# A change to a kernel

A Trainium2 kernel in Tile for eight cores. Each change is traced through the code before it is run; then its result is given, and at the end why.

## The inputs

From the reference program:

~~~python
kernel_name = 'mk_xattn_ffn_d1_seqx_r4_9c85bd'
~~~

The reference program's inputs, by name, type and shape, before any split over the cores:

~~~text
x: bfloat16 [8, 512, 256]
ctx_1024: bfloat16 [8, 512, 256]
L0_xattn_Wq: bfloat16 [256, 256]
L0_xattn_Wkv: bfloat16 [256, 512]
L0_xattn_Wo: bfloat16 [256, 256]
L0_xattn_rel_bias: bfloat16 [32, 16]
L0_ffn_gate_weight: bfloat16 [32, 256]
L0_ffn_e_score_correction_bias: bfloat16 [32]
L0_ffn_experts_gate_up: bfloat16 [32, 256, 256]
L0_ffn_experts_down: bfloat16 [32, 256, 128]
L0_ffn_shared_gate_w: bfloat16 [256, 256]
L0_ffn_shared_up_w: bfloat16 [256, 256]
L0_ffn_shared_down_w: bfloat16 [256, 256]
~~~

## The kernel

This version passes the check below. Lines that stand in the diff are not repeated here, as marked.

~~~python
# ... lines 1 to 12 stand in the diff
    return {"x": (ax, None, None), "ctx_1024": (ax, None, None)}
def _bucket(rel):
    rel = np.asarray(rel)
    b = (rel > 0).astype(np.int64) * 16
    a = np.abs(rel)
    af = np.maximum(a, 1).astype(np.float32)
# ... lines 19 to 49 stand in the diff
    wq_d, wkv_d, wo_d, rb_d = ins["L0_xattn_Wq"], ins["L0_xattn_Wkv"], ins["L0_xattn_Wo"], ins["L0_xattn_rel_bias"]
# ... lines 51 to 323 stand in the diff
~~~

## The check

Each version is built for the chip and then run in the instruction-level simulator with its race detector on. The run must end, and the outputs must be finite and agree with the reference within bounds. A version can fail by a data race, a semaphore race, a deadlock, NaN or inf, wrong values, a read of memory that it has not written, or a refusal by the build. The simulator fills memory that was never written with NaN and refuses most reads of bytes that still belong to an earlier tile. Tile gives a tile its slot at its first write; tiles of one tag take their slots in the order in which the code first writes them, while other ready work may be reordered; a deadlock over slots is found when the kernel is built.

## Change 1, to the kernel above

~~~diff
--- before.py
+++ after.py
@@ -1,12 +1,15 @@
 import numpy as np
 import ml_dtypes
+from contextlib import ExitStack
 from concourse import bass, mybir
 from concourse.libnrt import PhysicalAddress, get_dma_mask_from_physical, logical_to_physical_core_id
 BF = mybir.dt.bfloat16
+F16 = mybir.dt.float16
 F32 = mybir.dt.float32
 ALU = mybir.AluOpType
 ACT = mybir.ActivationFunctionType
 AX = mybir.AxisListType
+ENG = mybir.EngineType
 NH, D, E, NE = 16, 16, 256, 32
 def input_shard_spec():
     ax = ("core_a", "core_b", "hbm")
@@ -19,31 +22,18 @@
     large = 8 + (np.log(af / np.float32(8)).astype(np.float32) / np.float32(np.log(16.0)) * np.float32(8)).astype(np.int32)
     large = np.minimum(large, 15)
     return b + np.where(a < 8, a, large)
-def _consts():
-    c = np.zeros((32, 512 * 4 + 128), np.float32)
+def _const_bucket():
+    c = np.zeros((32, 512), np.float32)
     i = np.arange(511)
-    bk = _bucket(255 - i)
-    c[bk, i] = 1.0
-    blk = np.arange(512) // 128
-    for s in range(2):
-        for r in range(4):
-            m = 4 * s + r
-            c[m, 512:1024] = (blk - r >= 2) if s == 0 else (r - blk >= 2)
-            mm = np.zeros((16, 32), np.float32)
-            mm[:, 16 + r] = 1.0
-            c[m, 1024:1536] = mm.reshape(-1)
-    for r in range(4):
-        c[r, 1536:2048] = blk == r
-        mm = np.zeros((4, 32), np.float32)
-        mm[:, 16 + r] = 1.0
-        c[r, 2048:2176] = mm.reshape(-1)
+    c[_bucket(255 - i), i] = 1.0
     return c.astype(ml_dtypes.bfloat16)
-def _consts128():
-    ident = np.eye(128, dtype=np.float32)
-    sel = np.zeros((128, 128), np.float32)
-    for j in range(4):
-        sel[32 * j + 16, 32 * j:32 * j + 32] = 1.0
-    return np.concatenate([ident, sel, ident[::-1]], 1).astype(ml_dtypes.bfloat16)
+def _const_flip():
+    return np.eye(128, dtype=np.float32)[::-1].astype(ml_dtypes.bfloat16)
+def _const_ident():
+    return np.eye(128, dtype=np.float32).astype(np.float16)
+def _const_mask():
+    p = np.arange(128)
+    return np.stack([(p % 32) < 16, (p % 32) >= 16], 1).astype(np.float32)
 def kernel(tc, ins, outs):
     nc = tc.nc
     x_d, ctx_d, out_d = ins["x"], ins["ctx_1024"], outs[0]
@@ -51,273 +41,397 @@
     gate_d, gb_d = ins["L0_ffn_gate_weight"], ins["L0_ffn_e_score_correction_bias"]
     egu_d, ed_d = ins["L0_ffn_experts_gate_up"], ins["L0_ffn_experts_down"]
     sg_d, su_d, sd_d = ins["L0_ffn_shared_gate_w"], ins["L0_ffn_shared_up_w"], ins["L0_ffn_shared_down_w"]
-    cst_d = nc.inline_tensor(_consts(), name="cst32")
-    cst128_d = nc.inline_tensor(_consts128(), name="cst128")
-    from contextlib import ExitStack
+    cb_d = nc.inline_tensor(_const_bucket(), name="c_bucket")
+    cf_d = nc.inline_tensor(_const_flip(), name="c_flip")
+    ci_d = nc.inline_tensor(_const_ident(), name="c_ident")
+    cm_d = nc.inline_tensor(_const_mask(), name="c_mask")
     with ExitStack() as st:
         cp = st.enter_context(tc.sbuf_pool(name="cp", bufs=1))
         dp = st.enter_context(tc.tile_pool(name="dp", bufs=1, space=bass.MemoryType.DRAM))
         wk = st.enter_context(tc.sbuf_pool(name="wk", bufs=3))
+        psm = st.enter_context(tc.psum_pool(name="psm", bufs=2))
+        zz = cp.tile([128, 512], BF, name="zz")
+        nc.vector.memset(zz[:], 0.0)
         xt = cp.tile([128, 4, E], BF, name="xt")
-        nc.sync.dma_start(out=xt[:], in_=x_d[:].rearrange("b (t p) h -> p (b t) h", p=128))
-        ctxT = cp.tile([128, 2, 512], BF, name="ctxT")
         ctx = cp.tile([128, 4, E], BF, name="ctx")
-        nc.sync.dma_start(out=ctx[:], in_=ctx_d[:].rearrange("b (t p) h -> p (b t) h", p=128))
-        cst = cp.tile([32, 2176], BF, name="cst")
-        nc.scalar.dma_start(out=cst[:], in_=cst_d[:])
-        c128 = cp.tile([128, 384], BF, name="c128")
-        nc.gpsimd.dma_start(out=c128[:], in_=cst128_d[:])
-        ident, sel, flip = c128[:, 0:128], c128[:, 128:256], c128[:, 256:384]
+        xv = x_d[:].rearrange("b (t p) h -> p (b t) h", p=128)
+        cb = cp.tile([32, 512], BF, name="cb")
         rb = cp.tile([32, 16], BF, name="rb")
-        nc.scalar.dma_start(out=rb[:], in_=rb_d[:])
-        rb8 = cp.tile([8, 16], BF, name="rb8")
-        nc.gpsimd.dma_start(out=rb8[0:4, :], in_=rb_d[31:32, :].broadcast_to([4, 16]))
-        nc.gpsimd.dma_start(out=rb8[4:8, :], in_=rb_d[15:16, :].broadcast_to([4, 16]))
+        flip = cp.tile([128, 128], BF, name="flip")
+        ident = cp.tile([128, 128], F16, name="ident")
+        msk = cp.tile([128, 2], F32, name="msk")
         wkv = cp.tile([128, 2, 512], BF, name="wkv")
+        wq = cp.tile([128, 2, 256], BF, name="wq")
+        wo = cp.tile([128, 2, 256], BF, name="wo")
+        gbB = cp.tile([128, 32], BF, name="gbB")
+        bfar = cp.tile([128, 2, 2, 2], BF, name="bfar")
+        nc.sync.dma_start(out=xt[:, 0:2, :], in_=xv[:, 0:2, :])
+        nc.scalar.dma_start(out=ctx[:], in_=ctx_d[:].rearrange("b (t p) h -> p (b t) h", p=128))
+        nc.gpsimd.dma_start(out=flip[:], in_=cf_d[:])
+        nc.sync.dma_start(out=ident[:], in_=ci_d[:])
         nc.scalar.dma_start(out=wkv[:], in_=wkv_d[:].rearrange("(c p) n -> p c n", p=128))
-        wq = cp.tile([128, 2, 256], BF, name="wq")
-        nc.scalar.dma_start(out=wq[:], in_=wq_d[:].rearrange("(c p) n -> p c n", p=128))
-        wop = cp.tile([128, 4, 256], BF, name="wop")
-        nc.gpsimd.memset(wop[:], 0.0)
-        wo_v = wo_d[:].rearrange("(g j d) n -> j d g n", j=4, d=16)
-        for j in range(4):
-            nc.gpsimd.dma_start(out=wop[32 * j:32 * j + 16, :, :], in_=wo_v[j])
-        gbB = cp.tile([128, 32], BF, name="gbB")
+        nc.gpsimd.dma_start(out=rb[:], in_=rb_d[:])
+        nc.sync.dma_start(out=wq[:], in_=wq_d[:].rearrange("(c p) n -> p c n", p=128))
+        nc.gpsimd.dma_start(out=cb[:], in_=cb_d[:])
+        nc.scalar.dma_start(out=msk[:], in_=cm_d[:])
+        nc.sync.dma_start(out=xt[:, 2:4, :], in_=xv[:, 2:4, :])
+        for side, row in ((0, 15), (1, 31)):
+            for m in range(4):
+                nc.gpsimd.dma_start(out=bfar[32 * m:32 * m + 1, :, :, side],
+                                    in_=rb_d[row:row + 1, :].rearrange("o (c m s) -> o m c s", c=2, m=4)[:, m])
+        nc.gpsimd.dma_start(out=wo[:], in_=wo_d[:].rearrange("(c p) n -> p c n", p=128))
         nc.gpsimd.dma_start(out=gbB[:], in_=gb_d[:].unsqueeze(0).broadcast_to([128, 32]))
         gT = cp.tile([128, 2, 32], BF, name="gT")
-        nc.sync.dma_start_transpose(out=gT[:], in_=gate_d[:])
-        wqp = cp.tile([128, 2, 16, 32], BF, name="wqp")
-        wkp = cp.tile([128, 2, 16, 32], BF, name="wkp")
-        nc.vector.memset(wqp[:], 0.0)
-        nc.vector.memset(wkp[:], 0.0)
-        for c in range(2):
-            nc.vector.tensor_copy(wkp[:, c, :, 0:16], wkv[:, c, 0:256].rearrange("p (h d) -> p h d", d=16))
-            nc.vector.tensor_copy(wqp[:, c, :, 0:16], wq[:, c, :].rearrange("p (h d) -> p h d", d=16))
-        ak = cp.tile([8, 16, 32], BF, name="ak")
-        nc.vector.tensor_tensor(ak[:], cst[0:8, 1024:1536].rearrange("p (h c) -> p h c", c=32),
-                                rb8[:].unsqueeze(2).broadcast_to([8, 16, 32]), ALU.mult)
-        nh = cp.tile([128, 1], F32, name="nh")
-        nc.vector.memset(nh[:], -0.5)
         sgT = cp.tile([128, 2, 256], BF, name="sgT")
         suT = cp.tile([128, 2, 256], BF, name="suT")
         sdT = cp.tile([128, 2, 256], BF, name="sdT")
         wgu = [cp.tile([128, 2, 1024], BF, name=f"wgu{i}") for i in range(8)]
         wd = [cp.tile([128, 1, 1024], BF, name=f"wd{i}") for i in range(8)]
+        nc.sync.dma_start_transpose(out=gT[:], in_=gate_d[:])
         nc.sync.dma_start_transpose(out=sgT[:], in_=sg_d[:])
         nc.sync.dma_start_transpose(out=suT[:], in_=su_d[:])
         nc.sync.dma_start_transpose(out=sdT[:], in_=sd_d[:])
         for i in range(8):
             nc.sync.dma_start_transpose(out=wgu[i][:], in_=egu_d[4 * i:4 * i + 4].rearrange("e i h -> (e i) h"))
             nc.sync.dma_start_transpose(out=wd[i][:], in_=ed_d[4 * i:4 * i + 4].rearrange("e h i -> (e h) i"))
-        xn = cp.tile([128, 4, E], BF, name="xn")
-        xnT = cp.tile([128, 2, 512], BF, name="xnT")
-        qT = cp.tile([128, 4, 512], BF, name="qT")
-        kT = cp.tile([128, 4, 512], BF, name="kT")
-        va = cp.tile([128, 4, 16, 32], BF, name="va")
-        T = cp.tile([128, 16, 384], BF, name="T")
-        attnT = cp.tile([128, 4, 512], BF, name="attnT")
-        x2 = cp.tile([128, 4, E], F32, name="x2")
-        nc.gpsimd.memset(va[:, :, :, 16:32], 0.0)
-        nc.gpsimd.memset(va[:, :, :, 16:17], 1.0)
-        def ln_stats(src, t):
-            s6 = wk.tile([128, 6], F32, name="s6")
-            nc.vector.bn_stats(s6[:], src)
-            mv = wk.tile([128, 2], F32, name="mv")
-            nc.vector.bn_aggr(mv[:], s6[:])
-            rs = wk.tile([128, 1], F32, name="rs")
-            nc.vector.tensor_scalar(rs[:], mv[:, 1:2], 1e-5, None, ALU.add)
-            rs2 = wk.tile([128, 1], F32, name="rs2")
-            nc.gpsimd.tensor_tensor(rs2[:], rs[:], nh[:], ALU.pow)
-            rs = rs2
+        nh = cp.tile([128, 2], F32, name="nh")
+        nc.vector.memset(nh[:], -0.5)
+        one1 = cp.tile([128, 256], BF, name="one1")
+        nc.vector.memset(one1[:], 1.0)
+        onesS = cp.tile([128, 2, 32], BF, name="onesS")
+        nc.gpsimd.memset(onesS[:], 0.0)
+        for s in range(2):
+            nc.gpsimd.memset(onesS[:, s, 16 * s:16 * s + 16], 1.0)
+        va = cp.tile([128, 4, 2, 2, 4, 32], F16, name="va")
+        for s in range(2):
+            nc.gpsimd.memset(va[:, :, :, s, :, 16 - 16 * s:32 - 16 * s], 0.0)
+        every = [cp.tile([128, 8, 2, E], BF, name=f"every{h}") for h in range(2)]
+        nc.gpsimd.memset(every[0][:], 0.0)
+        nc.gpsimd.memset(every[1][:], 0.0)
+        ctxT = cp.tile([128, 2, 512], BF, name="ctxT")
+        kT = cp.tile([128, 2, 512], F16, name="kT")
+        qm = [cp.tile([128, 2, 2, 256], F16, name=f"qm{h}") for h in range(2)]
+        T = [cp.tile([128, 4, 384], BF, name=f"T{i}") for i in range(4)]
+        ew = cp.tile([16, 512], BF, name="ew")
+        attnT = [[cp.tile([128, 256], F16, name=f"attnT{h}{c}") for c in range(2)] for h in range(2)]
+        x2 = [cp.tile([128, 2, E], F32, name=f"x2_{h}") for h in range(2)]
+        xhT = [cp.tile([128, 2, 256], F16, name=f"xhT{h}") for h in range(2)]
+        xlT = [cp.tile([128, 2, 256], F16, name=f"xlT{h}") for h in range(2)]
+        cB = [cp.tile([128, 32, 256], BF, name=f"cB{h}") for h in range(2)]
+        res = [cp.tile([128, 2, E], BF, name=f"res{h}") for h in range(2)]
+        def stats(srcs):
+            mv = wk.tile([128, 2, 2], F32, name="mv")
+            for i, s in enumerate(srcs):
+                s6 = wk.tile([128, 6], F32, name="s6")
+                nc.vector.bn_stats(s6[:], s)
+                nc.vector.bn_aggr(mv[:, i, :], s6[:])
+            va_ = wk.tile([128, 2], F32, name="va_")
+            nc.vector.tensor_scalar(va_[:], mv[:, :, 1], 1e-5, None, ALU.add)
+            rs = wk.tile([128, 2], F32, name="rs")
+            nc.gpsimd.tensor_tensor(rs[:], va_[:], nh[:], ALU.pow)
             return mv, rs
-        with tc.psum_pool(name="ps0", bufs=2) as ps0:
-            wps = ps0.tile([16, 512], F32, name="pt")
-            nc.tensor.matmul(wps[:], rb[:], cst[:, 0:512], start=True, stop=True)
-            ew = cp.tile([16, 512], BF, name="ew")
-            nc.scalar.activation(ew[:], wps[:], ACT.Exp)
-            wd_dram = dp.tile([16, 512], BF, name="wscr")
-            nc.scalar.dma_start(out=wd_dram[:], in_=ew[:])
-            base = wd_dram[:]
-            for g in range(4):
-                src = bass.AP(base.tensor, base.offset + 4 * g * 512, [[1, 128], [512, 4], [1, 384]])
-                nc.scalar.dma_start(out=T[:, 4 * g:4 * g + 4, :], in_=src)
+        ms = st.enter_context(tc.manual_schedule(engines={ENG.PE, ENG.Activation, ENG.DVE}))
+        with tc.psum_pool(name="ps0", bufs=2) as ps0, tc.psum_pool(name="psw", bufs=1) as psw:
+            jk = psw.tile([128, 512], F32, name="jk")
+            def warm(n):
+                for _ in range(n):
+                    nc.tensor.matmul(jk[:], zz[:, 0:128], zz[:], start=True, stop=True, skip_group_check=True)
+            warm(7)
+            dm = wk.tile([1, 8], F32, name="dm")
+            nc.scalar.activation(dm[:], zz[0:1, 0:8], ACT.Exp)
             for c in range(2):
                 tp = ps0.tile([128, 512], BF, name="tp")
                 for t in range(4):
-                    nc.tensor.transpose(tp[:, 128 * t:128 * t + 128], ctx[:, t, 128 * c:128 * c + 128], flip)
-                nc.vector.tensor_copy(ctxT[:, c, :], tp[:])
-            for t in range(4):
-                mv, rs = ln_stats(xt[:, t, :], t)
-                nc.vector.tensor_scalar(xn[:, t, :], xt[:, t, :], mv[:, 0:1], rs[:], ALU.subtract, ALU.mult)
+                    nc.tensor.transpose(tp[:, 128 * t:128 * t + 128], ctx[:, t, 128 * c:128 * c + 128], flip[:])
+                nc.scalar.copy(ctxT[:, c, :], tp[:])
+            wps = ps0.tile([16, 512], F32, name="kp")
+            nc.tensor.matmul(wps[:], rb[:].rearrange("b (c m s) -> b c s m", c=2, m=4), cb[:], start=True, stop=True)
+            nc.scalar.activation(ew[:], wps[:], ACT.Exp)
+            wscr = dp.tile([16, 512], BF, name="wscr")
+            nc.scalar.dma_start(out=wscr[:], in_=ew[:])
+            base = wscr[:]
+            for i in range(4):
+                src = bass.AP(base.tensor, base.offset + 4 * i * 512, [[1, 128], [512, 4], [1, 384]])
+                (nc.scalar if i % 2 == 0 else nc.gpsimd).dma_start(out=T[i][:], in_=src)
+            def xnorm(h):
+                xs = [xt[:, 2 * h + i, :] for i in range(2)]
+                mv, rs = stats(xs)
+                xn = wk.tile([128, 2, E], F16, name="xn")
+                for i in range(2):
+                    nc.vector.tensor_scalar(xn[:, i, :], xs[i], mv[:, i, 0:1], rs[:, i:i + 1], ALU.subtract, ALU.mult)
+                return xn
+            def xq(h, xn):
+                xnT = wk.tile([128, 2, 256], F16, name="xnT")
+                tp = psm.tile([128, 2, 256], F16, name="mt")
+                for c in range(2):
+                    for i in range(2):
+                        nc.tensor.transpose(tp[:, c, 128 * i:128 * i + 128], xn[:, i, 128 * c:128 * c + 128], ident[:])
+                nc.vector.tensor_copy(xnT[:], tp[:])
+                qp = psm.tile([128, 2, 256], F32, name="mt")
+                for c in range(2):
+                    for cc in range(2):
+                        nc.tensor.matmul(qp[:, c, :], wq[:, cc, 128 * c:128 * c + 128], xnT[:, cc, :],
+                                         start=(c == 0 and cc == 0), stop=(cc == 1), skip_group_check=True)
+                for s in range(2):
+                    if s == 0:
+                        nc.vector.tensor_scalar(qm[h][:, :, s, :], qp[:], msk[:, s:s + 1], None, ALU.mult)
+                    else:
+                        nc.scalar.mul(qm[h][:, :, s, :], qp[:], msk[:, s:s + 1])
+            xnA = xnorm(0)
             for c in range(2):
-                tp = ps0.tile([128, 512], BF, name="tp")
-                for t in range(4):
-                    nc.tensor.transpose(tp[:, 128 * t:128 * t + 128], xn[:, t, 128 * c:128 * c + 128], ident)
-                nc.vector.tensor_copy(xnT[:, c, :], tp[:])
-            for g in range(4):
                 kp = ps0.tile([128, 512], F32, name="kp")
-                for c in range(2):
-                    nc.tensor.matmul(kp[:], wkp[:, c, 4 * g:4 * g + 4, :], ctxT[:, c, :], start=(c == 0), stop=False)
-                nc.tensor.matmul(kp[:], ak[:, 4 * g:4 * g + 4, :], cst[0:8, 512:1024], start=False, stop=True)
-                nc.vector.tensor_copy(kT[:, g, :], kp[:])
-                qp = ps0.tile([128, 512], F32, name="qp")
-                for c in range(2):
-                    nc.tensor.matmul(qp[:], wqp[:, c, 4 * g:4 * g + 4, :], xnT[:, c, :], start=(c == 0), stop=False)
-                nc.tensor.matmul(qp[:], cst[0:4, 2048:2176], cst[0:4, 1536:2048], start=False, stop=True)
-                nc.scalar.copy(qT[:, g, :], qp[:])
+                for cc in range(2):
+                    nc.tensor.matmul(kp[:], wkv[:, cc, 128 * c:128 * c + 128], ctxT[:, cc, :], start=(cc == 0), stop=(cc == 1))
+                nc.scalar.copy(kT[:, c, :], kp[:])
+            xq(0, xnA)
+            xnB = xnorm(1)
             for kb in range(4):
-                vp = ps0.tile([128, 256], F32, name="pt")
+                vp = ps0.tile([128, 256], F32, name="tp")
                 for c in range(2):
                     nc.tensor.matmul(vp[:], ctxT[:, c, 128 * kb:128 * kb + 128], wkv[:, c, 256:512], start=(c == 0), stop=(c == 1))
-                nc.vector.tensor_copy(va[:, kb, :, 0:16], vp[:].rearrange("p (h d) -> p h d", d=16))
-        with tc.psum_pool(name="pss", bufs=3) as pss, tc.psum_pool(name="pso", bufs=1) as pso, tc.sbuf_pool(name="pp", bufs=4) as pp:
-            for g in range(4):
-                ops = pso.tile([128, 512], F32, name="ops")
-                for kb in range(4):
-                    for u in range(2):
-                        sps = pss.tile([128, 2, 512], F32, name="sps")
-                        for i in range(2):
-                            j = 2 * u + i
-                            nc.tensor.matmul(sps[:, i, :], kT[32 * j:32 * j + 32, g, 128 * kb:128 * kb + 128],
-                                             qT[32 * j:32 * j + 32, g, :], start=True, stop=True, tile_position=(32 * j, 0))
-                        P = pp.tile([128, 2, 512], BF, name="P")
-                        nc.scalar.activation(P[:], sps[:], ACT.Exp)
-                        qlo, qhi = 128 * max(0, kb - 1), 128 * min(4, kb + 2)
-                        jlo = qlo - 128 * (kb - 1)
-                        h0 = 4 * g + 2 * u
-                        nc.vector.tensor_tensor(P[:, :, qlo:qhi], P[:, :, qlo:qhi], T[:, h0:h0 + 2, jlo:jlo + qhi - qlo], ALU.mult)
-                        for i in range(2):
-                            j = 2 * u + i
-                            nc.tensor.matmul(ops[32 * j:32 * j + 32, :], va[:, kb, 4 * g + j, :], P[:, i, :],
-                                             start=(kb == 0), stop=(kb == 3), tile_position=(0, 32 * j))
-                osb = wk.tile([128, 512], BF, name="osb")
-                nc.vector.tensor_copy(osb[:], ops[:])
-                rps = pso.tile([128, 512], F32, name="rps")
-                nc.tensor.matmul(rps[:], sel, osb[:], start=True, stop=True)
-                rc = wk.tile([128, 512], F32, name="rc")
-                nc.vector.reciprocal(rc[:], rps[:])
-                nc.vector.tensor_tensor(attnT[:, g, :], osb[:], rc[:], ALU.mult)
-        xh = cp.tile([128, 4, E], BF, name="xh")
-        xl = cp.tile([128, 4, E], BF, name="xl")
-        xhT = cp.tile([128, 2, 512], BF, name="xhT")
-        xlT = cp.tile([128, 2, 512], BF, name="xlT")
-        cT = cp.tile([32, 512], BF, name="cT")
-        cB = cp.tile([128, 32, 512], BF, name="cB")
-        lg = cp.tile([128, 4, 32], F32, name="lg")
-        with tc.psum_pool(name="ps1", bufs=2) as ps1:
-            for t in range(4):
-                pp_ = ps1.tile([128, 256], F32, name="pw")
-                for g in range(4):
-                    nc.tensor.matmul(pp_[:], attnT[:, g, 128 * t:128 * t + 128], wop[:, g, :], start=(g == 0), stop=(g == 3))
-                nc.vector.tensor_tensor(x2[:, t, :], pp_[:], xt[:, t, :], ALU.add)
-                mv, rs = ln_stats(x2[:, t, :], t)
-                xf = wk.tile([128, E], F32, name="xf")
-                nc.vector.tensor_scalar(xf[:], x2[:, t, :], mv[:, 0:1], rs[:], ALU.subtract, ALU.mult)
-                nc.scalar.copy(xh[:, t, :], xf[:])
-                nc.vector.tensor_tensor(xl[:, t, :], xf[:], xh[:, t, :], ALU.subtract)
-                tp = ps1.tile([128, 4, 128], BF, name="tp2")
-                for c in range(2):
-                    nc.tensor.transpose(tp[:, c, :], xh[:, t, 128 * c:128 * c + 128], ident)
-                    nc.tensor.transpose(tp[:, 2 + c, :], xl[:, t, 128 * c:128 * c + 128], ident)
-                nc.vector.tensor_copy(xhT[:, :, 128 * t:128 * t + 128], tp[:, 0:2, :])
-                nc.scalar.copy(xlT[:, :, 128 * t:128 * t + 128], tp[:, 2:4, :])
-                lp = ps1.tile([128, 32], F32, name="lp")
-                for c in range(2):
-                    nc.tensor.matmul(lp[:], xhT[:, c, 128 * t:128 * t + 128], gT[:, c, :], start=(c == 0), stop=False)
-                for c in range(2):
-                    nc.tensor.matmul(lp[:], xlT[:, c, 128 * t:128 * t + 128], gT[:, c, :], start=False, stop=(c == 1))
-                nc.scalar.activation(lg[:, t, :], lp[:], ACT.Exp, scale=-1.0)
-            sc = cp.tile([128, 4, 32], F32, name="sc")
-            nc.vector.tensor_scalar(sc[:], lg[:], 1.0, None, ALU.add)
-            nc.vector.reciprocal(sc[:], sc[:])
-            sfc = cp.tile([128, 4, 32], F32, name="sfc")
-            nc.vector.tensor_tensor(sfc[:], sc[:], gbB[:].unsqueeze(1).broadcast_to([128, 4, 32]), ALU.add)
-            gm = cp.tile([128, 4, 8], F32, name="gm")
+                vv = vp[:].rearrange("p (c m s d) -> p c m s d", c=2, m=4, s=2)
+                nc.vector.tensor_copy(va[:, kb, :, 0, :, 0:16], vv[:, :, :, 0, :])
+                nc.vector.tensor_copy(va[:, kb, :, 1, :, 16:32], vv[:, :, :, 1, :])
+            xq(1, xnB)
+        def chain(h):
+            xf, xh, xl = [], [], []
+            for i in range(2):
+                wp = psm.tile([128, 256], F32, name="mt")
+                for c in range(2):
+                    nc.tensor.matmul(wp[:], attnT[h][c][:, 128 * i:128 * i + 128], wo[:, c, :], start=(c == 0), stop=(c == 1))
+                nc.vector.tensor_tensor(x2[h][:, i, :], wp[:], xt[:, 2 * h + i, :], ALU.add)
+            mv, rs = stats([x2[h][:, i, :] for i in range(2)])
+            yield
+            for i in range(2):
+                f = wk.tile([128, E], F32, name="xf")
+                nc.vector.tensor_scalar(f[:], x2[h][:, i, :], mv[:, i, 0:1], rs[:, i:i + 1], ALU.subtract, ALU.mult)
+                hi = wk.tile([128, E], F16, name="xh")
+                nc.gpsimd.tensor_copy(hi[:], f[:])
+                xf.append(f)
+                xh.append(hi)
+            yield
+            for i in range(2):
+                lo = wk.tile([128, E], F16, name="xl")
+                nc.vector.tensor_tensor(lo[:], xf[i][:], xh[i][:], ALU.subtract)
+                xl.append(lo)
+            tp = psm.tile([128, 2, 256], F16, name="mt")
+            for i in range(2):
+                for c in range(2):
+                    nc.tensor.transpose(tp[:, c, 128 * i:128 * i + 128], xh[i][:, 128 * c:128 * c + 128], ident[:])
+            nc.vector.tensor_copy(xhT[h][:], tp[:])
+            yield
+            tp = psm.tile([128, 2, 256], F16, name="mt")
+            for i in range(2):
+                for c in range(2):
+                    nc.tensor.transpose(tp[:, c, 128 * i:128 * i + 128], xl[i][:, 128 * c:128 * c + 128], ident[:])
+            nc.vector.tensor_copy(xlT[h][:], tp[:])
+            yield
+            lp = psm.tile([128, 2, 32], F32, name="mt")
+            k = 0
+            for i in range(2):
+                for src in (xhT[h], xlT[h]):
+                    for c in range(2):
+                        nc.tensor.matmul(lp[:, i, :], src[:, c, 128 * i:128 * i + 128], gT[:, c, :], start=(k == 0), stop=(k == 7),
+                                         skip_group_check=True)
+                        k += 1
+            sc = wk.tile([128, 2, 32], F32, name="sc")
+            if h == 0:
+                nc.scalar.activation(sc[:], lp[:], ACT.Exp, scale=-1.0)
+                nc.vector.tensor_scalar(sc[:], sc[:], 1.0, None, ALU.add)
+                nc.vector.reciprocal(sc[:], sc[:])
+            else:
+                nc.scalar.activation(sc[:], lp[:], ACT.Tanh, scale=0.5)
+                nc.vector.tensor_scalar(sc[:], sc[:], 0.5, 0.5, ALU.mult, ALU.add)
+            yield
+            sfc = wk.tile([128, 2, 32], F32, name="sfc")
+            nc.vector.tensor_tensor(sfc[:], sc[:], gbB[:].unsqueeze(1).broadcast_to([128, 2, 32]), ALU.add)
+            gm = wk.tile([128, 2, 8], F32, name="gm")
             nc.vector.tensor_reduce(gm[:], sfc[:].rearrange("p t (g e) -> p t g e", e=4), AX.X, ALU.max)
-            m8 = cp.tile([128, 4, 8], F32, name="m8")
-            gr = cp.tile([128, 4, 8], F32, name="gr")
-            for t in range(4):
+            m8 = wk.tile([128, 2, 8], F32, name="m8")
+            gr = wk.tile([128, 2, 8], F32, name="gr")
+            for t in range(2):
                 nc.vector.max(m8[:, t, :], gm[:, t, :])
             nc.vector.memset(m8[:, :, 4:8], 3.0e38)
-            for t in range(4):
+            for t in range(2):
                 nc.vector.match_replace(gr[:, t, :], m8[:, t, :], gm[:, t, :], -3.0e38)
             nc.vector.tensor_tensor(gr[:], gr[:], gm[:], ALU.not_equal)
-            mk = cp.tile([128, 4, 32], F32, name="mk")
+            yield
+            mk = wk.tile([128, 2, 32], F32, name="mk")
             nc.vector.tensor_tensor(mk[:].rearrange("p t (g e) -> p (t g) e", e=4),
                                     sfc[:].rearrange("p t (g e) -> p (t g) e", e=4),
-                                    gr[:].rearrange("p t g -> p (t g)").unsqueeze(2).broadcast_to([128, 32, 4]), ALU.mult)
-            t8 = cp.tile([128, 4, 8], F32, name="t8")
-            mr = cp.tile([128, 4, 32], F32, name="mr")
-            for t in range(4):
+                                    gr[:].rearrange("p t g -> p (t g)").unsqueeze(2).broadcast_to([128, 16, 4]), ALU.mult)
+            t8 = wk.tile([128, 2, 8], F32, name="t8")
+            mr = wk.tile([128, 2, 32], F32, name="mr")
+            for t in range(2):
                 nc.vector.max(t8[:, t, :], mk[:, t, :])
             nc.vector.memset(t8[:, :, 6:8], 3.0e38)
-            for t in range(4):
+            for t in range(2):
                 nc.vector.match_replace(mr[:, t, :], t8[:, t, :], mk[:, t, :], -3.0e38)
             nc.vector.tensor_tensor(mr[:], mr[:], mk[:], ALU.not_equal)
             nc.vector.tensor_tensor(sc[:], sc[:], mr[:], ALU.mult)
-            dn = cp.tile([128, 4], F32, name="dn")
+            yield
+            dn = wk.tile([128, 2], F32, name="dn")
             nc.vector.tensor_reduce(dn[:], sc[:], AX.X, ALU.add)
             nc.vector.tensor_scalar(dn[:], dn[:], 1e-20, None, ALU.add)
             nc.vector.reciprocal(dn[:], dn[:])
             nc.vector.tensor_scalar(dn[:], dn[:], 2.5, None, ALU.mult)
-            cw = cp.tile([128, 4, 32], BF, name="cw")
-            nc.vector.tensor_tensor(cw[:], sc[:], dn[:].unsqueeze(2).broadcast_to([128, 4, 32]), ALU.mult)
-            cps = ps1.tile([32, 512], BF, name="tp2")
-            for t in range(4):
-                nc.tensor.transpose(cps[:, 128 * t:128 * t + 128], cw[:, t, :], ident)
+            cw = wk.tile([128, 2, 32], F16, name="cw")
+            nc.vector.tensor_tensor(cw[:], sc[:], dn[:].unsqueeze(2).broadcast_to([128, 2, 32]), ALU.mult)
+            yield
+            cps = psm.tile([32, 256], F16, name="mt")
+            for t in range(2):
+                nc.tensor.transpose(cps[:, 128 * t:128 * t + 128], cw[:, t, :], ident[:])
+            cT = wk.tile([32, 256], BF, name="cT")
             nc.vector.tensor_copy(cT[:], cps[:])
-            c_dram = dp.tile([32, 512], BF, name="cscr")
-            nc.sync.dma_start(out=c_dram[:], in_=cT[:])
-            for i in range(8):
-                nc.sync.dma_start(out=cB[:, 4 * i:4 * i + 4, :],
-                                  in_=c_dram[4 * i:4 * i + 4, :].rearrange("e t -> (e t)").unsqueeze(0).broadcast_to([128, 2048]))
-        res = cp.tile([128, 4, E], BF, name="res")
-        every = cp.tile([128, 8, 4, E], BF, name="every")
-        nc.gpsimd.memset(every[:], 0.0)
-        with tc.psum_pool(name="psa", bufs=1) as psa, tc.psum_pool(name="psg", bufs=3) as psg, tc.sbuf_pool(name="hp", bufs=4) as hp:
-            acc = [psa.tile([128, 2, 256], F32, name=f"acc{i}") for i in range(2)]
-            units = [("s", 0), ("s", 1)] + [("e", e) for e in range(NE)]
-            for n, (kind, e) in enumerate(units):
-                gp = psg.tile([128, 512], F32, name="gp")
-                up = psg.tile([128, 512], F32, name="up")
-                for c in range(2):
-                    lg_ = sgT[:, c, 128 * e:128 * e + 128] if kind == "s" else wgu[e // 4][:, c, 256 * (e % 4):256 * (e % 4) + 128]
-                    nc.tensor.matmul(gp[:], lg_, xhT[:, c, :], start=(c == 0), stop=(c == 1))
-                for c in range(2):
-                    lu_ = suT[:, c, 128 * e:128 * e + 128] if kind == "s" else wgu[e // 4][:, c, 256 * (e % 4) + 128:256 * (e % 4) + 256]
-                    nc.tensor.matmul(up[:], lu_, xhT[:, c, :], start=(c == 0), stop=(c == 1))
-                sg = hp.tile([128, 512], BF, name="sg")
+            cd = dp.tile([32, 256], BF, name=f"cscr{h}")
+            nc.sync.dma_start(out=cd[:], in_=cT[:])
+            for i in range(4):
+                nc.sync.dma_start(out=cB[h][:, 8 * i:8 * i + 8, :],
+                                  in_=cd[8 * i:8 * i + 8, :].rearrange("e t -> (e t)").unsqueeze(0).broadcast_to([128, 2048]))
+            yield
+        def step(g):
+            if g is not None:
+                next(g, None)
+        with tc.psum_pool(name="pss", bufs=2) as pss, tc.psum_pool(name="pso", bufs=2) as pso, tc.sbuf_pool(name="pp", bufs=6) as pp:
+            pairs = [(h, c, s, kp) for h in range(2) for c in range(2) for s in range(2) for kp in range(2)]
+            def scores(pr):
+                h, c, s, kp = pr
+                Ps = []
+                for mp in range(2):
+                    sps = pss.tile([128, 2, 2, 256], F32, name="sps")
+                    far = []
+                    for b in range(2):
+                        kb = 2 * kp + b
+                        for i in range(2):
+                            m = 2 * mp + i
+                            nc.tensor.matmul(sps[:, i, b, :], kT[32 * m:32 * m + 32, c, 128 * kb:128 * kb + 128],
+                                             qm[h][32 * m:32 * m + 32, c, s, :], start=(b == 0), stop=False,
+                                             tile_position=(32 * m, 0), skip_group_check=True)
+                        fq = [q for q in range(2) if abs(kb - (2 * h + q)) >= 2]
+                        if fq:
+                            far.append((b, 128 * fq[0], 128 * fq[-1] + 128))
+                    for b, lo, hi in far:
+                        for i in range(2):
+                            m = 2 * mp + i
+                            nc.tensor.matmul(sps[:, i, b, lo:hi], bfar[32 * m:32 * m + 1, c, s, kp:kp + 1].broadcast_to([1, 128]),
+                                             one1[32 * m:32 * m + 1, 0:hi - lo], start=False, stop=False,
+                                             tile_position=(32 * m, 0), skip_group_check=True)
+                    P = pp.tile([128, 2, 2, 256], BF, name="P")
+                    nc.scalar.activation(P[:], sps[:], ACT.Exp)
+                    for b in range(2):
+                        kb = 2 * kp + b
+                        nq = [q for q in range(2) if abs(kb - (2 * h + q)) < 2]
+                        if nq:
+                            lo, hi = 128 * nq[0], 128 * nq[-1] + 128
+                            j = 256 * h + lo - 128 * (kb - 1)
+                            nc.vector.tensor_tensor(P[:, :, b, lo:hi], P[:, :, b, lo:hi],
+                                                    T[2 * c + s][:, 2 * mp:2 * mp + 2, j:j + hi - lo], ALU.mult)
+                    Ps.append(P)
+                return Ps
+            os_ = {}
+            def pv(pr, Ps):
+                h, c, s, kp = pr
+                if (s, kp) == (0, 0):
+                    os_[h, c] = pso.tile([128, 2, 256], F32, name="os")
+                o = os_[h, c]
+                for what in range(2):
+                    for b in range(2):
+                        for m in range(4):
+                            w = va[:, 2 * kp + b, c, s, m, :] if what == 0 else onesS[:, s, :]
+                            nc.tensor.matmul(o[32 * m:32 * m + 32, what, :], w, Ps[m // 2][:, m % 2, b, :],
+                                             start=(what == 0 and (s, kp, b) == (0, 0, 0)), stop=False,
+                                             tile_position=(0, 32 * m), skip_group_check=True)
+                if (s, kp) == (1, 1):
+                    rc = wk.tile([128, 256], F32, name="rc")
+                    nc.vector.reciprocal(rc[:], o[:, 1, :])
+                    nc.vector.tensor_tensor(attnT[h][c][:], o[:, 0, :], rc[:], ALU.mult)
+            gen = None
+            prev = None
+            for n, pr in enumerate(pairs + [None]):
+                cur = scores(pr) if pr is not None else None
+                if prev is not None:
+                    pv(*prev)
+                if n >= 9:
+                    if gen is None:
+                        gen = chain(0)
+                    step(gen)
+                    if n == 9:
+                        pass
+                prev = (pr, cur)
+            for _ in gen:
+                pass
+        with tc.psum_pool(name="psa", bufs=2) as psa, tc.psum_pool(name="psg", bufs=2) as psg, tc.sbuf_pool(name="hp", bufs=4) as hp:
+            def gu(h, n):
+                up = psg.tile([128, 2, 256], F32, name="up")
+                gp = psg.tile([128, 2, 256], F32, name="gp")
+                for which, dst in ((1, up), (0, gp)):
+                    for j in range(2):
+                        for c in range(2):
+                            if n == 0:
+                                w = (suT if which else sgT)[:, c, 128 * j:128 * j + 128]
+                            else:
+                                e = 2 * (n - 1) + j
+                                w = wgu[e // 4][:, c, 256 * (e % 4) + 128 * which:256 * (e % 4) + 128 * which + 128]
+                            nc.tensor.matmul(dst[:, j, :], w, xhT[h][:, c, :], start=(j == 0 and c == 0), stop=(c == 1),
+                                             skip_group_check=True)
+                sg = hp.tile([128, 2, 256], BF, name="sg")
                 nc.scalar.activation(sg[:], gp[:], ACT.Silu)
-                if kind == "e":
-                    sg2 = hp.tile([128, 512], BF, name="sg2")
-                    nc.gpsimd.tensor_tensor(sg2[:], sg[:], cB[:, e, :], ALU.mult)
-                    sg = sg2
-                hh = hp.tile([128, 512], BF, name="hh")
-                nc.vector.tensor_tensor(hh[:], sg[:], up[:], ALU.mult)
-                rd = sdT[:, e, :] if kind == "s" else wd[e // 4][:, 0, 256 * (e % 4):256 * (e % 4) + 256]
-                for t in range(4):
-                    nc.tensor.matmul(acc[t // 2][:, t % 2, :], hh[:, 128 * t:128 * t + 128], rd,
-                                     start=(n == 0 and t % 2 == 0), stop=(n == len(units) - 1), skip_group_check=True)
-            for t in range(4):
-                nc.vector.tensor_tensor(res[:, t, :], acc[t // 2][:, t % 2, :], x2[:, t, :], ALU.add)
+                hh = hp.tile([128, 2, 256], BF, name="hh")
+                if n == 0:
+                    nc.vector.tensor_tensor(hh[:], sg[:], up[:], ALU.mult)
+                else:
+                    uc = hp.tile([128, 2, 256], BF, name="uc")
+                    nc.vector.tensor_tensor(uc[:], up[:], cB[h][:, 2 * (n - 1):2 * n, :], ALU.mult)
+                    nc.vector.tensor_tensor(hh[:], sg[:], uc[:], ALU.mult)
+                return hh
+            accs = {}
+            def down(h, n, hh):
+                if n == 0:
+                    accs[h] = psa.tile([128, 2, 256], F32, name="acc")
+                acc = accs[h]
+                for j in range(2):
+                    if n == 0:
+                        w = sdT[:, j, :]
+                    else:
+                        e = 2 * (n - 1) + j
+                        w = wd[e // 4][:, 0, 256 * (e % 4):256 * (e % 4) + 256]
+                    for t in range(2):
+                        nc.tensor.matmul(acc[:, t, :], hh[:, j, 128 * t:128 * t + 128], w,
+                                         start=(n == 0 and j == 0 and t == 0), stop=(n == 16 and j == 1), skip_group_check=True)
+                if n == 16:
+                    for t in range(2):
+                        nc.vector.tensor_tensor(res[h][:, t, :], acc[:, t, :], x2[h][:, t, :], ALU.add)
+            gen = chain(1)
+            prev = None
+            for h in range(2):
+                for n in range(17):
+                    hh = gu(h, n)
+                    if prev is not None:
+                        down(*prev)
+                    if h == 0:
+                        step(gen)
+                        if n >= 14:
+                            for _ in gen:
+                                pass
+                    prev = (h, n, hh)
+            down(*prev)
         out_v = out_d[:].rearrange("r (t p) h -> p r t h", p=128)
-        with tc.collective(replica_groups=[list(range(8))], shared_outs=[every[:]], sems=1) as cc:
-            recv = cc.sems[0]
-            for arm in tc.SwitchCoreId([mybir.EngineType.Pool], n=512):
-                r = arm.logical % 8
-                if r != 0:
-                    me = arm.pa.phys
-                    dst = None
-                    base_l = arm.logical - r
-                    dp_ = logical_to_physical_core_id(base_l, arm.node_id_4, trn_type="TRN2")
-                    pa = PhysicalAddress.from_phys(dp_)
-                    mask = get_dma_mask_from_physical(me, dp_)
-                    es = [k for k in range(16) if mask >> k & 1][:8]
-                    m8_ = sum(1 << k for k in es)
-                    cc.remote_dma(every[:, r, :, :], res[:], remote_sem=recv, pid=pa.pnc, routing_id=pa.rid, dma_engine_mask=m8_)
-                else:
-                    cc.wait_entry_barrier(synchronizes=[every[:]])
-                    cc.wait_inc(recv, 7 * 8, acquire=[every[:]])
-        nc.sync.dma_start(out=out_v[:, 0], in_=res[:])
-        for r in range(1, 8):
-            nc.sync.dma_start(out=out_v[:, r], in_=every[:, r, :, :])
+        for h in range(2):
+            with tc.collective(replica_groups=[list(range(8))], shared_outs=[every[h][:]], sems=1) as cc:
+                recv = cc.sems[0]
+                for arm in tc.SwitchCoreId([ENG.Pool], n=512):
+                    r = arm.logical % 8
+                    if r != 0:
+                        me = arm.pa.phys
+                        dst = logical_to_physical_core_id(arm.logical - r, arm.node_id_4, trn_type="TRN2")
+                        pa = PhysicalAddress.from_phys(dst)
+                        mask = get_dma_mask_from_physical(me, dst)
+                        es = [k for k in range(16) if mask >> k & 1][:8]
+                        m8_ = sum(1 << k for k in es)
+                        cc.remote_dma(every[h][:, r, :, :], res[h][:], remote_sem=recv, pid=pa.pnc, routing_id=pa.rid, dma_engine_mask=m8_)
+                    else:
+                        cc.wait_entry_barrier(synchronizes=[every[h][:]])
+                        cc.wait_inc(recv, 7 * 8, acquire=[every[h][:]])
+            nc.sync.dma_start(out=out_v[:, 0, 2 * h:2 * h + 2], in_=res[h][:])
+            for r in range(1, 8):
+                nc.sync.dma_start(out=out_v[:, r, 2 * h:2 * h + 2], in_=every[h][:, r, :, :])
~~~

### Trace

1. The diff, hunk by hunk.
 - Header: adds `ExitStack`, `F16`, `ENG`. The mask constants go; `c_bucket`, `c_flip`, `c_ident` (F16) and `c_mask` arrive.
 - Loads: split over three queues; new tiles `bfar`, `msk`, `wo`, `onesS`, `zz`, `one1`; `every` becomes two tiles.
 - A `manual_schedule` over PE, Activation and DVE.
 - Prologue: pools `ps0`, `psw`, `psm`; two heads share a 32-row group through `qm`.
 - Attention: split by query half `h`, with tags `sps`, `os`, `P`.
 - Router: a generator `chain(h)`, tag `mt`.
 - FFN: two halves, tags `up`, `gp`, `acc`.
 - Output: two collectives, one per half.

2. PSUM space. Prologue: `mt` 2 banks, `tp` 2, `kp` 2, `jk` 1, so 7 of 8. Attention: `sps` is 2·2·256·4 = 4 KiB, two banks, twice, so 4; `os` 2; `mt` 2; total 8. FFN: `acc` 2, `up` 2, `gp` 2, `mt` 2; total 8. Each phase fits.

3. SBUF. The large items are `wgu` 32 KiB, `wd` 16, `cB` 32, `every` 16, `T` 12. With the rest `cp` is near 145 KiB; `wk` adds about 21, and `pp` or `hp` 12. That is some 30 KiB under the 208 KiB usable.

4. Head order. Head = 8c + 2m + s, so chunk `c` of K has rows 32m + 16s + d. `msk` keeps `(p % 32) < 16` for s = 0, so a 32-row product with `qm[h][..., s, :]` contains one head only. Both `s` slices are written, s = 0 by DVE and s = 1 by ACT. Both read the bank of `qp`; Tile serialises two engines on one bank within a tensor.

5. Is the bias table in the right order? The weights `"b (c m s) -> b c s m"` give `ew` row 8c + 4s + m. `T[i]` loads rows 4i to 4i+3, and is read as `T[2 * c + s][:, 2 * mp:2 * mp + 2, ...]`, indexed by m. It agrees. The highest element in a row is 127 + 383 = 510, inside 512.

6. Window offsets, `j = 256 * h + lo - 128 * (kb - 1)`. h=0, kb=0: lo 0, j 128, length 256, ends at 384. h=0, kb=2: lo 128, j 0, length 128. h=1, kb=1: q=2, j 256, ends 384. h=1, kb=3: j 0, length 256. For kb = 0, 2 and 3 they equal the former `jlo` values; the one for h=1, kb=1 lies 256 further, inside the former window.

7. Far bias: are the sides swapped? Formerly row 31 served key block minus query block at least 2, row 15 the reverse. Now side 0 is row 15, and `kp` = 0 covers kb 0 and 1, which are far only from queries 2 and 3. Side 1 is row 31 for kb 2 and 3. Correct. The DMA writes `bfar` at partitions 32m, exactly the partition that the K = 1 matmul reads, so the unwritten rows stay untouched.

8. Written-bits in `sps`. Index i selects a whole bank. `start=(b == 0)` clears bank i and writes columns 0–255; b = 1 has clear bits at columns 256–511 and overwrites; the far matmul then adds on set bits. Different row tiles of one tiling mode may not write one bank and quadrant at the same time: bank i of one tile only takes m = 2mp + i, far matmul included. `sps` alternates slots with mp, so a slot sees the same row tiles each time, with an ACT read between.

9. `os`. Four column tiles write four quadrants of one bank. The Trainium skill's PSUM page says that `first_mm` clears bank × quadrants written, so each m clears its own. For (s,kp,b) = (0,0,0), `what` = 0 starts; `what` = 1 finds clear bits and overwrites; later trips add. For s = 1, `va` has zeros in columns 0:16 (the memset `16 - 16 * s:32 - 16 * s`) and values in 16:32, so the rows of s = 0 gain zero. `onesS` sums in the same rows. No zero denominator arises, since both s are finished at (1,1), before `reciprocal`. `stop` never becomes true, but the last flag has no effect in hardware, and `skip_group_check=True` stands on these calls.

10. The other shared banks: `qp` starts only at c = cc = 0; `lp` at k = 0; `up` and `gp` at j = c = 0; `acc` at n = j = t = 0. Each later column range is disjoint and overwrites first.

11. Operand types. Transposes have matching types: `ctx` and `flip` BF into BF, F16 with `ident` into F16. Several matmuls mix F16 with BF (`va` with `P`, `xhT` with `wgu`). The Trainium skill does not say that such a pair is refused; it separates only fp32 loading and FP8. The step-0 weight operand of `bfar` lies within the column-step range that it gives for fast weight load. A residual risk remains here. Pool reads only SBUF: `f`, `va_`, `nh`.

12. Can in-order engines deadlock? At trip n, `scores` takes two `P` and two `sps`; two older `P` are live, 4 of 6. Each `sps` is freed by its own exp before a third is needed. `os` for (1,0) waits for (0,0), whose `attnT` product was issued in the trip for pair 4. `chain(0)` starts at n = 9, after `pv` of pair 7 at n = 8 wrote `attnT[0][1]`. Eight of its nine steps run at n = 9 to 16 and the drain loop finishes it.

13. FFN order. `chain(1)` needs `attnT[1]`, completed by `pv` of pair 15 at n = 16. It is stepped after each `gu(0, n)` and its nine steps are done at n = 8, before `gu(1, 0)` reads `xhT[1]`. `cB[0]` is loaded before `uc` for h = 0, n = 1. `wk` has 3 slots; `xf`, `xh`, `xl` take two per chain, read within two steps. At h = 1, n = 0, `down(0, 16)` writes `res[0]` first. No cycle appears.

14. Router maths: `0.5*tanh(x/2)+0.5` equals the sigmoid. The F16 high and low split carries more bits than the former BF split. `broadcast_to([128, 16, 4])` matches 2·8 groups.

15. DMA: `wscr`, `cscr0` and `cscr1` are pool tiles, so the reads wait on the writes; the hand-built AP on `base.tensor` is as before, now also on Pool. `cB[h]` slices of 8×256 match 2048.

16. Collectives: each sends `res[h]` [128,2,256] into `every[h][:, r]`, with 7 senders of 8 engines and a wait for 56. Buffers are separate per half, each zeroed by its memset. Could increments of the second meet the first's wait? Each `tc.collective` requests its own `sems=1` and has its own `wait_entry_barrier`; the internals are not printed, so no fault can be shown.

17. Forecast: no fault follows from the lines. The riskiest new access is the K = 1 far matmul sharing the score bank, closed by its identical `tile_position=(32 * m, 0)` and `start=False`. The remaining doubt is a builder rule on mixed types or the paired collectives. A pass is expected.

Verdict before the run: it passes the check (chance of passing: 77 in 100).

### Result

The version was refused by the build.

~~~text
AssertionError: matmul: the stationary operand (lhsT) lowers to [[16, 32], [8, 2], [1, 2], [2, 4]], which must be a [K, M] pattern with exactly one free dimension (got 4 dims including the partition dim); slice or rearrange lhsT so its free dims merge (the compiler back end: "RHS AP can only have one free dimension")
~~~

## Trying a fix

The message refuses a stationary operand whose pattern is [[16, 32], [8, 2], [1, 2], [2, 4]]. The first pair is the partitions of `rb`: 32 rows with a pitch of 16 elements. The other three are c (step 8, count 2), s (step 1, count 2) and m (step 2, count 4) of `rb[:].rearrange("b (c m s) -> b c s m", c=2, m=4)`. Steps 8, 1, 2 cannot merge, so three free dims stand where one is allowed. The change brought this permutation in through the `wps` matmul. The repair can give that matmul plain `rb[:]` and must still hand `T[2 * c + s]` the heads 8c + 2m + s, indexed by m. With plain weights, `ew` row equals head, so `T[i]` starts at row 8·(i // 2) + i % 2 and steps two rows, 1024 elements. The DRAM-side load can carry this step without another tile or copy. The other printed stationary operands, the `bfar` broadcast included, have one free dim.

~~~diff
--- before.py
+++ after.py
@@ -146,5 +146,5 @@
                 nc.scalar.copy(ctxT[:, c, :], tp[:])
             wps = ps0.tile([16, 512], F32, name="kp")
-            nc.tensor.matmul(wps[:], rb[:].rearrange("b (c m s) -> b c s m", c=2, m=4), cb[:], start=True, stop=True)
+            nc.tensor.matmul(wps[:], rb[:], cb[:], start=True, stop=True)
             nc.scalar.activation(ew[:], wps[:], ACT.Exp)
             wscr = dp.tile([16, 512], BF, name="wscr")
@@ -152,5 +152,5 @@
             base = wscr[:]
             for i in range(4):
-                src = bass.AP(base.tensor, base.offset + 4 * i * 512, [[1, 128], [512, 4], [1, 384]])
+                src = bass.AP(base.tensor, base.offset + (8 * (i // 2) + i % 2) * 512, [[1, 128], [1024, 4], [1, 384]])
                 (nc.scalar if i % 2 == 0 else nc.gpsimd).dma_start(out=T[i][:], in_=src)
             def xnorm(h):
~~~

Plain `rb[:]` has one free dim of 16. The four loads start at rows 0, 1, 8 and 9; the last reads rows 9, 11, 13 and 15, ending at element 15·512 + 510, inside `wscr`. No tile or slot is added. The refusal came early in the build, so later lines are untested: mixed F16 and BF products, the K = 1 matmuls, the manual order and the two collectives may hide a second fault. A pass is somewhat more likely than not. Chance of passing: 66 in 100.

The patched version failed with a semaphore race.

~~~text
concourse.bass_interp.WorkerRaceCondition: Worker process crashed during simulation: 8 (exit code 1)
Worker 8 raised bass_rust.SemaphoreRace: Pool (I-1854) waits for semaphore $255 monotonic_255 >= 16, which can be met by core 7 (I-1850) (incremented it to 2), core 6 (I-1850) (incremented it to 4), core 4 (I-1850) (incremented it to 6), core 1 (I-1850) (incremented it to 8), core 5 (I-1850) (incremented it to 10), core 0 (I-1850) (incremented it to 12), core 2 (I-1850) (incremented it to 14), core 3 (I-1850) (incremented it to 16) and also by core 6 (I-1850) (incremented it to 4), core 4 (I-1850) (incremented it to 6), core 1 (I-1850) (incremented it to 8), core 5 (I-1850) (incremented it to  [cut]
~~~

### A second try, on top of the first

The first fault is gone: the version builds, and a second fault that the refusal hid now shows. Pool's I-1854 waits for semaphore $255 >= 16, which eight I-1850 increments of 2 meet. The other printed list begins without core 7, so a further increment, likely in the part cut off, must replace it. Change 1 turned one `tc.collective` into two. A core past the first entry barrier can likely signal readiness for the second while core 7's first signal is still on its way to a peer. That second increment is ordered neither after the peer's wait nor after the increments it counts. One repair is to leave one round of entry signals. One collective over both `every` tiles does so, with two data semaphores, so each half keeps its buffer, send and count of 7 · 8 = 56. Keeping two collectives would need extra acknowledgements among all cores, or another way to keep the second round of entry signals from meeting the first wait.

~~~diff
--- before.py
+++ after.py
@@ -417,20 +417,22 @@
             down(*prev)
         out_v = out_d[:].rearrange("r (t p) h -> p r t h", p=128)
+        with tc.collective(replica_groups=[list(range(8))], shared_outs=[every[0][:], every[1][:]], sems=2) as cc:
+            recv = [cc.sems[0], cc.sems[1]]
+            for arm in tc.SwitchCoreId([ENG.Pool], n=512):
+                r = arm.logical % 8
+                if r != 0:
+                    me = arm.pa.phys
+                    dst = logical_to_physical_core_id(arm.logical - r, arm.node_id_4, trn_type="TRN2")
+                    pa = PhysicalAddress.from_phys(dst)
+                    mask = get_dma_mask_from_physical(me, dst)
+                    es = [k for k in range(16) if mask >> k & 1][:8]
+                    m8_ = sum(1 << k for k in es)
+                    for h in range(2):
+                        cc.remote_dma(every[h][:, r, :, :], res[h][:], remote_sem=recv[h], pid=pa.pnc, routing_id=pa.rid, dma_engine_mask=m8_)
+                else:
+                    cc.wait_entry_barrier(synchronizes=[every[0][:], every[1][:]])
+                    for h in range(2):
+                        cc.wait_inc(recv[h], 7 * 8, acquire=[every[h][:]])
         for h in range(2):
-            with tc.collective(replica_groups=[list(range(8))], shared_outs=[every[h][:]], sems=1) as cc:
-                recv = cc.sems[0]
-                for arm in tc.SwitchCoreId([ENG.Pool], n=512):
-                    r = arm.logical % 8
-                    if r != 0:
-                        me = arm.pa.phys
-                        dst = logical_to_physical_core_id(arm.logical - r, arm.node_id_4, trn_type="TRN2")
-                        pa = PhysicalAddress.from_phys(dst)
-                        mask = get_dma_mask_from_physical(me, dst)
-                        es = [k for k in range(16) if mask >> k & 1][:8]
-                        m8_ = sum(1 << k for k in es)
-                        cc.remote_dma(every[h][:, r, :, :], res[h][:], remote_sem=recv, pid=pa.pnc, routing_id=pa.rid, dma_engine_mask=m8_)
-                    else:
-                        cc.wait_entry_barrier(synchronizes=[every[h][:]])
-                        cc.wait_inc(recv, 7 * 8, acquire=[every[h][:]])
             nc.sync.dma_start(out=out_v[:, 0, 2 * h:2 * h + 2], in_=res[h][:])
             for r in range(1, 8):
~~~

With one collective, no second round of readiness signals exists to meet the wait for 16, as in the kernel that passed. Seven senders add 8 to each data semaphore, so each half still gathers 56 before its reads. New risks are the two buffers in `shared_outs` and two sends in one arm; SBUF use is unchanged. The numbers have not yet been compared with the reference, so a value fault may remain. A pass is likely. Chance of passing: 77 in 100.

The patched version passed the check.

The run confirms both mends together, on the simulator and not on a chip. The patch cures both faults. It gives up the separate collective per half: both sends now stand in one switch arm, scheduled as a unit, so the early send of `res[0]` may be lost. For the refusal, the load of `rb` was another place to permute. That two collectives "would need extra acknowledgements among all cores" was not tested.

## Why change 1 failed

The rule that decides the refusal comes from the message: a stationary operand must be a [K, M] pattern with one free dimension. Two neighbouring free dims, each of count above 1, merge only where the outer step equals the inner step times the inner count. Before the change the `wps` matmul took plain `rb[:]`, and `T` was loaded in head order, so nothing was permuted.

The second fault has a rule of its own. For a wait for at least a count, an increment that it did not count is safe when ordered after the wait, or after the increments that the wait counted; otherwise, where it can replace a counted one, it races. The kernel before the change had one collective, hence one round of entry signals, and nothing later could be added to that count. A separate data semaphore and buffer per half do not protect it, since the reported wait is for 16, met by increments of 2 from all eight cores, while the wait on a semaphore of `cc.sems` is for 7 * 8 = 56, from seven senders. That the extra increment belongs to the second collective is an inference, which the pass with a single collective bears out.

On a chip. The build refuses this version, so no program exists and nothing reaches a chip.

The trace in hindsight. Step 5 visited the very operand and checked only which head each `ew` row holds; that part is right. It took for granted that TensorE accepts a permuted view as weights. Writing the steps beside the counts would have shown three free dims that cannot merge.

Step 11 was the place for operand legality, yet it looked only at dtypes, SBUF access for Pool, and the step range for `bfar`. The mixed F16 and BF pairs that it left as a risk are in the patched version too, which passed. The earlier `wkp[:, c, 4 * g:4 * g + 4, :]` has free dims that merge, so it was no precedent for a permuted operand.

Step 16 asked whether increments of the second collective could meet the first's wait, which was the right question. It leaned on the separate `sems=1` and barrier calls, which do not show that the entry signals are separate, and then let the doubt rest because the internals are not printed. Step 17 kept that doubt but named the far matmul as the riskiest new access; neither failing run reported it.

To carry over. When a change permutes a matmul's stationary operand through `rearrange`, write its [step, count] pairs and check that all free dims merge into one; a correct head order says nothing about that. The permutation can move to a DMA that loads the result. When a change splits one collective into two, ask what orders the second round of entry signals after each core's first wait, or after the increments that this wait counts; separate data semaphores do not.
